# A change to a kernel

A Trainium2 kernel in Tile for eight cores. Each change is traced through the code before it is run; then its result is given, and at the end why.

## The inputs

From the reference program:

~~~python
kernel_name = 'mk_decoder_postln_d1_seqx_r4_b66292'
~~~

The reference program's inputs, by name, type and shape, before any split over the cores:

~~~text
x: bfloat16 [8, 512, 256]
ctx_1024: bfloat16 [8, 512, 256]
mask_Bx16xSxS2_ff0: bfloat16 [8, 16, 512, 512]
L0_attn_Wq_amp: bfloat16 [256, 256]
L0_attn_Wk_amp: bfloat16 [256, 256]
L0_attn_Wq_phi: bfloat16 [256, 256]
L0_attn_Wk_phi: bfloat16 [256, 256]
L0_attn_Wv: bfloat16 [256, 256]
L0_attn_Wo: bfloat16 [256, 256]
L0_attn_score_log_scale: bfloat16 [16]
L0_xattn_W_q: bfloat16 [256, 512]
L0_xattn_W_k: bfloat16 [256, 512]
L0_xattn_W_v: bfloat16 [256, 256]
L0_xattn_W_o: bfloat16 [256, 256]
L0_xattn_lambda_q1: bfloat16 [16, 16]
L0_xattn_lambda_k1: bfloat16 [16, 16]
L0_xattn_lambda_q2: bfloat16 [16, 16]
L0_xattn_lambda_k2: bfloat16 [16, 16]
L0_xattn_rms_scale: bfloat16 [16]
L0_ffn_w_router: bfloat16 [256]
L0_ffn_w_block: bfloat16 [256, 256]
~~~

## The kernel

This version passes the check below. Parts that the changes do not touch are left out, as marked.

~~~python
import contextlib
from collections import deque
import concourse.bass as bass
import concourse.tile as tile
from concourse import mybir
F32 = mybir.dt.float32
BF = mybir.dt.bfloat16
I32 = mybir.dt.int32
ACT = mybir.ActivationFunctionType
ALU = mybir.AluOpType
AX = mybir.AxisListType
ET = mybir.EngineType
PI = 3.1415925
# ... lines 14 to 18 left out
        "mask_Bx16xSxS2_ff0": (b, None, None, None),
    }
def bc(ap, n):
    return ap.unsqueeze(len(ap.shape)).broadcast_to(list(ap.shape) + [n])
def kernel(tc, ins, outs):
    nc = tc.nc
    out = outs[0]
    T, V, S, G, D = nc.tensor, nc.vector, nc.scalar, nc.gpsimd, nc.sync
    QB = [(0, 96), (96, 96), (192, 64)]
    with contextlib.ExitStack() as stack:
# ... lines 29 to 35 stand in the diff
        def const(shape, dt, name, tag=None):
            return cp.tile(shape, dt, name=name, tag=tag or name)
        def load_w(key, eng, cols):
            t = const([128, 2, cols], BF, "w_" + key)
            eng.dma_start(out=t[:], in_=ins[key].rearrange("(b p) d -> p b d", p=128))
            return t
        x_sb = const([128, 4, 256], BF, "x_sb")
        lsl = const([128, 16], BF, "lsl")
        S.dma_start(out=lsl[:], in_=ins["L0_attn_score_log_scale"][:].partition_broadcast(128))
        D.dma_start(out=x_sb[:], in_=ins["x"][0].rearrange("(t p) d -> p t d", p=128))
        w_qa = load_w("L0_attn_Wq_amp", S, 256)
        w_ka = load_w("L0_attn_Wk_amp", D, 256)
        w_qp = load_w("L0_attn_Wq_phi", S, 256)
        w_kp = load_w("L0_attn_Wk_phi", D, 256)
        S.preload_act_table_set("exp_and_others")
        w_v = load_w("L0_attn_Wv", D, 256)
        ctx_sb = const([128, 4, 256], BF, "ctx_sb")
        D.dma_start(out=ctx_sb[:], in_=ins["ctx_1024"][0].rearrange("(t p) d -> p t d", p=128))
        xw_k = load_w("L0_xattn_W_k", D, 512)
        w_o = load_w("L0_attn_Wo", D, 256)
        xw_v = load_w("L0_xattn_W_v", D, 256)
        xw_q = load_w("L0_xattn_W_q", D, 512)
        lams = const([128, 4, 256], BF, "lams")
        for i, key in enumerate(("lambda_q1", "lambda_k1", "lambda_q2", "lambda_k2")):
            D.dma_start(out=lams[:, i, :], in_=ins["L0_xattn_" + key][:, :].flatten().partition_broadcast(128))
        rms = const([128, 16], BF, "rms")
        D.dma_start(out=rms[:], in_=ins["L0_xattn_rms_scale"][:].partition_broadcast(128))
        xw_o = load_w("L0_xattn_W_o", D, 256)
# ... lines 64 to 73 stand in the diff
        S.activation(esl[:], lsl[:], ACT.Exp)
        tri = const([128, 128], BF, "tri")
        G.memset(tri[:], 1.0)
        G.affine_select(out=tri[:], in_=tri[:], compare_op=ALU.is_ge, fill=0.0, base=0,
                        pattern=[[1, 128]], channel_multiplier=-1)
        identf = const([128, 128], F32, "identf")
        G.tensor_copy(identf[:], ident[:])
        vaug = const([128, 4, 16, 17], BF, "vaug")
        xv = const([128, 4, 2, 16, 17], BF, "xv")
        V.memset(vaug[:, :, :, 16:17], 1.0)
        V.memset(xv[:, :, :, :, 16:17], 1.0)
        onesf = const([128, 128], F32, "onesf")
        V.memset(onesf[:], 1.0)
        onesb = const([128, 1], BF, "onesb")
        V.memset(onesb[:], 1.0)
        mhalf = const([128, 16], F32, "mhalf")
        V.memset(mhalf[:], -0.5)
        mov = [const([128, 4, 2, 256], BF, f"mov{j}") for j in range(4)]
        tie = const([128, 2, 256], F32, "tie")
        def transpose_w(dst, w, ev):
            pt = ps.tile([128, 2, 256], BF, name="ptw", tag="ms")
            for i in range(2):
                for b in range(2):
# ... lines 97 to 103 stand in the diff
            for i in range(2):
                for b in range(2):
                    T.transpose(pt[:, i, b * 128:(b + 1) * 128], src[:, tp * 2 + b, i * 128:(i + 1) * 128], ident[:])
            (S.copy if ev == "a" else V.tensor_copy)(dst[:, :, tp * 256:(tp + 1) * 256], pt[:])
        def proj(j0, tp):
            p = ps.tile([128, 2, 512], F32, name="pj", tag="sc")
            for t2 in range(2):
                tb = tp * 2 + t2
                for ib in range(2):
# ... lines 113 to 126 stand in the diff
        rq = const([128, 4, 32], F32, "rq")
        def rsqrt_dve(y, v, n, shape=None):
            nv = wp.tile([128, n], F32, name="nw_v")
            t = wp.tile([128, n], F32, name="nw_t")
            V.tensor_scalar(nv[:], v, -0.5, None, op0=ALU.mult)
            V.tensor_single_scalar(t[:].bitcast(I32), v.bitcast(I32), 1, op=ALU.logical_shift_right)
            V.tensor_scalar(y.bitcast(I32), t[:].bitcast(I32), -1, 0x5F3759DF, op0=ALU.mult, op1=ALU.add)
            for _ in range(3):
                V.tensor_tensor(t[:], y, y, op=ALU.mult)
                V.tensor_tensor(t[:], t[:], nv[:], op=ALU.mult)
                V.scalar_tensor_tensor(y, t[:], 1.5, y, op0=ALU.add, op1=ALU.mult)
        def norm_sq(tp, eng):
            sl = slice(tp * 2, tp * 2 + 2)
            af = amp[:, sl, :].rearrange("p t f -> p (t f)")
            eng.tensor_tensor(sq[:, sl].rearrange("p t h d -> p (t h d)"), af, af, op=ALU.mult)
            eng.tensor_tensor(sq8[:, sl], sq[:, sl, :, 0:8], sq[:, sl, :, 8:16], op=ALU.add)
        def norm_rs(tp):
            sl = slice(tp * 2, tp * 2 + 2)
            v = wp.tile([128, 64], F32, name="nrm_v")
            V.tensor_reduce(out=ss[:, sl, :], in_=sq8[:, sl], axis=AX.X, op=ALU.add)
            V.tensor_scalar(v[:], ss[:, sl, :].rearrange("p t h -> p (t h)"), 1.0 / 16, 1e-6, op0=ALU.mult, op1=ALU.add)
            rsqrt_dve(rq[:, sl, :].rearrange("p t h -> p (t h)"), v[:], 64)
            V.scalar_tensor_tensor(rq[:, sl, 0:16], rq[:, sl, 0:16], 0.25,
                                   esl[:].unsqueeze(1).broadcast_to([128, 2, 16]), op0=ALU.mult, op1=ALU.mult)
        def norm_an(tp, eng):
            sl = slice(tp * 2, tp * 2 + 2)
            eng.tensor_tensor(an[:, sl].rearrange("p t (h d) -> p (t h) d", d=16),
                              amp[:, sl, :].rearrange("p t (h d) -> p (t h) d", d=16),
                              bc(rq[:, sl, :].rearrange("p t h -> p (t h)"), 16), op=ALU.mult)
        def prod(tp, s, src):
            sl = slice(tp * 2, tp * 2 + 2)
            V.tensor_tensor(qk[:, sl, :, s, :].rearrange("p t h d -> p (t h) d"),
                            an[:, sl, :].rearrange("p t (h d) -> p (t h) d", d=16),
                            src[:, sl, :].rearrange("p t (h d) -> p (t h) d", d=16), op=ALU.mult)
        def qk_tr(tp, cg):
            pt = ps.tile([128, 2, 2, 2, 128], BF, name="ptqk", tag="ms")
            for a in range(2):
                for b in range(2):
                    c = a * 4 + cg * 2 + b
                    for t in range(2):
# ... lines 167 to 172 stand in the diff
        def vproj(tb):
            p = ps.tile([128, 256], F32, name="pv", tag="ms")
# ... lines 175 to 180 stand in the diff
        transpose_w(wT[:, :, 3, :], w_ka, "v")
        pa0 = proj(2, 0)
        transpose_x(xT, x_sb, 1)
        pa1 = proj(2, 1)
        S.activation(amp[:, 0:2, :], pa0[:], ACT.Softplus)
        transpose_w(wT[:, :, 0, :], w_qp, "v")
        transpose_w(wT[:, :, 1, :], w_kp, "v")
        S.activation(amp[:, 2:4, :], pa1[:], ACT.Softplus)
# ... lines 189 to 229 stand in the diff
        woT = const([128, 2, 256], BF, "woT")
        xwo = const([128, 2, 256], BF, "xwo")
        nlam = const([128, 16], F32, "nlam")
        nswr = const([128, 1], F32, "nswr")
        wbc = const([128, 2, 256], BF, "wbc")
        bg = deque()
        def pow_half(dst, src, scale, n):
            tmp = wp.tile([128, 16], F32, name="rst")
            G.tensor_scalar(tmp[:, 0:n], src, scale, 1e-5, op0=ALU.mult, op1=ALU.add)
            G.tensor_tensor(dst, tmp[:, 0:n], mhalf[:, 0:n], op=ALU.pow)
        ov = {}
        cur = {}
        def self_units(hf):
            res = []
            o = wp.tile([128, 2, 256], BF, name="oself")
            ov["s", hf] = o
            step = 2 if hf == 0 else 1
            for g in range(2):
                for h0 in range(g * 8, g * 8 + 8, step):
                    res.append(self_unit(hf, g, h0, h0 == g * 8, h0 + step == g * 8 + 8, o))
            return res
        def self_unit(hf, g, h0, first, last, o):
            st = {}
            def scores():
                sp = st["sp"] = ps.tile([128, 2, 512], F32, name="sps", tag="sc")
                if hf == 0:
                    for kb, off in ((0, 0), (1, 256)):
# ... lines 257 to 284 stand in the diff
                pr = st["pr"]
                if first:
                    cur["av"] = ps.tile([128, 2, 8, 17], F32, name="avs", tag="av")
                a = cur["av"]
                fl = [first]
                def mm(outp, l, r, stop):
                    T.matmul(outp, l, r, start=fl[0], stop=stop, skip_group_check=True)
                    fl[0] = False
                if hf == 0:
                    for i in range(2):
                        for qb, kb, o_ in ((0, 0, 0), (1, 0, 128), (1, 1, 256)):
                            mm(a[:, qb, h0 + i - g * 8, :], pr[:, i, o_:o_ + 128], vaug[:, kb, h0 + i, :], qb == kb)
                else:
                    for qb, kb, o_ in ((0, 0, 0), (0, 1, 256), (0, 2, 512), (1, 0, 128), (1, 1, 384), (1, 2, 640), (1, 3, 768)):
                        mm(a[:, qb, h0 - g * 8, :], pr[:, o_:o_ + 128], vaug[:, kb, h0, :], kb == qb + 2)
                if last:
                    rr = rself[:, hf, g]
                    V.reciprocal(rr, a[:, :, :, 16])
                    V.tensor_tensor(o[:, :, g * 128:(g + 1) * 128].rearrange("p q (h d) -> p q h d", d=16),
# ... lines 304 to 310 stand in the diff
            def f1():
                pt = ps.tile([128, 2, 2, 128], BF, name="pt3", tag="ms")
                for ib in range(2):
                    for qb in range(2):
                        T.transpose(pt[:, ib, qb, :], o[:, qb, ib * 128:(ib + 1) * 128], ident[:])
                oT = st["oT"] = wp.tile([128, 2, 256], BF, name="oT")
                V.tensor_copy(oT[:], pt[:].rearrange("p a b c -> p a (b c)"))
            def f2():
                p = st["p"] = ps.tile([128, 2, 256], F32, name="po", tag="ms")
                first = True
                for qb in range(2):
                    T.matmul(p[:, qb, :], ident[:], x_sb[:, hf * 2 + qb, :], start=first, stop=False, skip_group_check=True)
                    first = False
                    for ib in range(2):
                        T.matmul(p[:, qb, :], st["oT"][:, ib, qb * 128:(qb + 1) * 128], woT[:, ib, :], start=False,
# ... lines 326 to 333 left out
            def f3():
                for i in range(2):
                    V.tensor_scalar(x1[:, hf * 2 + i, :], st["p"][:, i, :], st["mv"][:, i, 0:1], st["rs"][:, i:i + 1],
                                    op0=ALU.subtract, op1=ALU.mult)
                V.tensor_copy(x1b[:, sl, :], x1[:, sl, :])
            def f4():
                pt = ps.tile([128, 2, 2, 128], BF, name="pt4", tag="ms")
                for ib in range(2):
                    for qb in range(2):
                        T.transpose(pt[:, ib, qb, :], x1b[:, hf * 2 + qb, ib * 128:(ib + 1) * 128], ident[:])
                x1T = st["x1T"] = wp.tile([128, 2, 256], BF, name="x1T")
                V.tensor_copy(x1T[:], pt[:].rearrange("p a b c -> p a (b c)"))
                st["qz"] = wp.tile([128, 4, 256], BF, name="qz")
            def f5(cc):
                def f():
                    p = ps.tile([128, 2, 256], F32, name="pq", tag="ms")
                    for i in range(2):
                        c = cc * 2 + i
                        for ib in range(2):
                            T.matmul(p[:, i, :], xw_q[:, ib, c * 128:(c + 1) * 128], st["x1T"][:, ib, :], start=(ib == 0), stop=(ib == 1))
                    V.tensor_scalar(st["qz"][:, cc * 2:cc * 2 + 2, :], p[:], 0.25, None, op0=ALU.mult)
                return f
# ... lines 356 to 371 stand in the diff
        mload = deque((hf, h) for hf in range(2) for h in heads)
        def load_mask():
            if not mload:
                return
            hf, h = mload.popleft()
            t = mp.tile([128, 3, 512], BF, name="mst")
            mst[hf, h] = t
            v = msrc[0, h, hf * 256:(hf + 1) * 256, :]
            D.dma_start(out=t[0:96, 0:2, :], in_=v[0:192, :].rearrange("(b p) k -> p b k", p=96))
            D.dma_start(out=t[0:96, 2, :], in_=v[160:256, :])
            c, j = divmod(h, 4)
            D.dma_start(out=t[96:128, :, :], in_=kT[32 * j:32 * j + 32, c, :].unsqueeze(1).broadcast_to([32, 3, 512]))
        def x_units(hf):
            o = wp.tile([128, 2, 256], BF, name="ox")
            ov["x", hf] = o
            return [x_unit(hf, cp2, j, kb, o) for cp2 in range(2) for j in range(4) for kb in range(4)]
        def x_unit(hf, cp2, j, kb, o):
            st = {}
            def scores():
                sp = st["sp"] = ps.tile([128, 2, 2, 256], F32, name="spx", tag="sc")
                for i in range(2):
                    c = cp2 * 2 + i
                    for b, (off, n) in enumerate(QB):
# ... lines 395 to 400 stand in the diff
                pr = st["pr"] = pp.tile([128, 2, 2, 256], BF, name="prX", tag="pr")
                S.activation(pr[:], st["sp"][:], ACT.Exp)
            def av():
                pr = st["pr"]
                if kb == 0:
                    cur["avx"] = ps.tile([128, 2, 2, 2, 17], F32, name="avx", tag="av")
                a = cur["avx"]
                first = kb == 0
                for i in range(2):
                    c = cp2 * 2 + i
                    for s in range(2):
                        for qb in range(2):
                            T.matmul(a[:, qb, i, s, :], pr[:, i, s, qb * 128:(qb + 1) * 128], xv[:, kb, s, 4 * c + j, :],
                                     start=first, stop=(kb == 3), skip_group_check=True)
                            first = False
                if kb == 3:
                    x_norm(a)
            def x_norm(a):
                rr = rx[:, hf, cp2, j]
# ... lines 420 to 429 left out
                V.tensor_reduce(out=s4[:], in_=dsq[:], axis=AX.X, op=ALU.add)
                r4 = wp.tile([128, 4], F32, name="r4")
                pow_half(r4[:], s4[:], 1.0 / 16, 4)
                def fin():
                    V.tensor_tensor(o[:].rearrange("p q (c j d) -> p q c j d", c=4, j=4)[:, :, cp2 * 2:cp2 * 2 + 2, j, :],
                                    d[:].rearrange("p (q h) d -> p q h d", q=2), bc(r4[:].rearrange("p (q h) -> p q h", q=2), 16), op=ALU.mult)
                    if j == 3:
                        fx = fin_x[hf]
                        if cp2 == 0:
                            bg.append(fx["half0"])
# ... lines 440 to 446 stand in the diff
        def x_finish(hf):
            sl = slice(hf * 2, hf * 2 + 2)
            st = {}
            def tr(ib):
                pt = ps.tile([128, 2, 128], BF, name="pt5", tag="ms")
                for qb in range(2):
                    T.transpose(pt[:, qb, :], ov["x", hf][:, qb, ib * 128:(ib + 1) * 128], ident[:])
                V.tensor_copy(st["oT"][:, ib, :], pt[:].rearrange("p a b -> p (a b)"))
            def half0():
                st["oT"] = wp.tile([128, 2, 256], BF, name="oT")
                tr(0)
            def g1():
                tr(1)
            def g2():
                oT = st["oT"]
                p = st["p"] = ps.tile([128, 2, 256], F32, name="po", tag="ms")
                pT = st["pT"] = ps.tile([128, 2, 256], F32, name="poT", tag="ms")
                first = True
                for qb in range(2):
                    for src in (x1b, x1lo):
                        T.matmul(p[:, qb, :], ident[:], src[:, hf * 2 + qb, :], start=first, stop=False, skip_group_check=True)
                        first = False
                first = True
                for eb in range(2):
                    for qb in range(2):
                        T.matmul(pT[:, eb, qb * 128:(qb + 1) * 128], x1b[:, hf * 2 + qb, eb * 128:(eb + 1) * 128], ident[:],
                                 start=first, stop=False, skip_group_check=True)
                        first = False
                for ib in range(2):
                    for qb in range(2):
                        T.matmul(p[:, qb, :], oT[:, ib, qb * 128:(qb + 1) * 128], xwo[:, ib, :], start=False, stop=(ib == 1), skip_group_check=True)
                for ib in range(2):
                    for eb in range(2):
                        T.matmul(pT[:, eb, :], xwo[:, ib, eb * 128:(eb + 1) * 128], oT[:, ib, :], start=False, stop=(ib == 1), skip_group_check=True)
                s6 = wp.tile([128, 2, 6], F32, name="lnst")
                mv = st["mv"] = wp.tile([128, 2, 2], F32, name="lnmv")
                rs = st["rs"] = wp.tile([128, 2], F32, name="lnrs")
                for i in range(2):
                    V.bn_stats(s6[:, i, :], p[:, i, :])
                    V.bn_aggr(mv[:, i, :], s6[:, i, :])
                pow_half(rs[:], mv[:, :, 1], 1.0, 2)
                raw = st["raw"] = wp.tile([128, 2], F32, name="raw")
                for i in range(2):
                    scr = wp.tile([128, 256], F32, name="scr", bufs=1)
                    V.scalar_tensor_tensor(scr[:], p[:, i, :], 1.0, wr[:], op0=ALU.mult, op1=ALU.mult, accum_out=raw[:, i:i + 1])
                xrT = st["xrT"] = wp.tile([128, 2, 256], BF, name="xrT")
                (S.copy if hf == 1 else V.tensor_copy)(xrT[:], pT[:])
            def g3():
                p, mv, rs = st["p"], st["mv"], st["rs"]
                raw = st["raw"]
                V.scalar_tensor_tensor(raw[:], mv[:, :, 0], nswr[:], raw[:], op0=ALU.mult, op1=ALU.add)
                V.tensor_tensor(sc[:, sl], raw[:], rs[:], op=ALU.mult)
                dg = wp.tile([128, 2, 128], F32, name="dg", bufs=1)
                for i in range(2):
                    V.tensor_scalar(dg[:, i, :], identf[:], sc[:, hf * 2 + i:hf * 2 + i + 1], None, op0=ALU.mult)
                st["dg"] = dg
                for i in range(2):
                    V.tensor_scalar(x2[:, hf * 2 + i, :], p[:, i, :], mv[:, i, 0:1], rs[:, i:i + 1], op0=ALU.subtract, op1=ALU.mult)
            def g4():
                pb = st["pb"] = ps.tile([128, 256], F32, name="pb", tag="ms")
                for i in range(2):
                    T.matmul(pb[:, i * 128:(i + 1) * 128], onesf[:], st["dg"][:, i, :], start=True, stop=True)
                ph = ps.tile([128, 2, 256], F32, name="ph", tag="ms")
                for qb in range(2):
                    for ib in range(2):
                        T.matmul(ph[:, qb, :], st["xrT"][:, ib, qb * 128:(qb + 1) * 128], wbc[:, ib, :], start=(ib == 0), stop=(ib == 1))
# ... lines 513 to 515 left out
                        V.tensor_scalar(h[:, i, :], ph[:, i, :], st["rs"][:, i:i + 1], None, op0=ALU.mult)
                else:
                    st["ph"] = ph
                t2 = wp.tile([128, 2], F32, name="t2")
                r2 = wp.tile([128, 2], F32, name="r2")
                G.tensor_tensor(t2[:], st["rs"][:], st["rs"][:], op=ALU.mult)
                G.tensor_tensor(t2[:], t2[:], st["mv"][:, :, 1], op=ALU.mult)
                pow_half(r2[:], t2[:], 4.0, 2)
                for i in range(2):
                    G.tensor_scalar(yb[:, hf * 2 + i, :], x2[:, hf * 2 + i, :], 2.0, r2[:, i:i + 1], op0=ALU.mult, op1=ALU.mult)
            def own(rk):
                for i in range(2):
                    cmp = wp.tile([128, 256], F32, name="cmp", bufs=1)
                    V.scalar_tensor_tensor(cmp[:], st["pb"][:], sc[:, hf * 2 + i:hf * 2 + i + 1], tie[:, i, :], op0=ALU.subtract,
                                           op1=ALU.is_gt, accum_out=rk[:, i:i + 1])
# ... lines 531 to 537 stand in the diff
                    for i in range(2):
                        S.activation(g[:, i, :], st["ph"][:, i, :], ACT.Gelu_apprx_tanh, scale=st["rs"][:, i:i + 1])
            def ln3():
                g = st["g"]
                z = wp.tile([128, 2, 256], F32, name="z", tag="z")
                s6 = wp.tile([128, 2, 6], F32, name="lnst")
                mv = wp.tile([128, 2, 2], F32, name="lnmv")
                rs = wp.tile([128, 2], F32, name="lnrs")
                nb = wp.tile([128, 2], F32, name="lnnb")
                (G if hf == 0 else V).tensor_tensor(z[:], g[:], x2[:, sl, :], op=ALU.add)
                for i in range(2):
                    V.bn_stats(s6[:, i, :], z[:, i, :])
                    V.bn_aggr(mv[:, i, :], s6[:, i, :])
# ... lines 551 to 561 stand in the diff
            return lambda: transpose_x(ctxT, ctx_sb, tp)
        def k_proj(c):
            def f():
                p = ps.tile([128, 512], F32, name="pk", tag="ms")
                for ib in range(2):
                    T.matmul(p[:], xw_k[:, ib, c * 128:(c + 1) * 128], ctxT[:, ib, :], start=(ib == 0), stop=(ib == 1))
                V.tensor_copy(kT[:, c, :], p[:])
            return f
        def xv_proj(tb):
            def f():
                p = ps.tile([128, 256], F32, name="pxv", tag="ms")
                for ib in range(2):
                    T.matmul(p[:], ctxT[:, ib, tb * 128:(tb + 1) * 128], xw_v[:, ib, :], start=(ib == 0), stop=(ib == 1))
                V.tensor_copy(xv[:, tb, 0, :, 0:16], p[:].rearrange("p (h d) -> p h d", d=16))
                G.tensor_tensor(xv[:, tb, 1, :, 0:16], xv[:, tb, 0, :, 0:16], bc(nlam[:], 16), op=ALU.mult)
            return f
        def lam():
            lp = wp.tile([128, 2, 256], F32, name="lp", tag="z")
            l2 = wp.tile([128, 2, 16], F32, name="l2")
            lv = lams[:].rearrange("p (a b) c -> p a b c", b=2)
            G.tensor_tensor(lp[:], lv[:, :, 0, :], lv[:, :, 1, :], op=ALU.mult)
            V.tensor_reduce(out=l2[:], in_=lp[:].rearrange("p a (h d) -> p a h d", d=16), axis=AX.X, op=ALU.add)
            S.activation(l2[:], l2[:], ACT.Exp)
            V.tensor_tensor(nlam[:], l2[:, 1, :], l2[:, 0, :], op=ALU.subtract)
            V.tensor_scalar(nlam[:], nlam[:], -0.8, None, op0=ALU.add)
        def wo_scale():
            rrow = wp.tile([128, 128], F32, name="rrow", bufs=1)
            G.tensor_tensor(rrow[:].rearrange("p (a d) -> p a d", d=16), rms[:].unsqueeze(1).broadcast_to([128, 8, 16]),
# ... lines 590 to 592 left out
            V.tensor_scalar(xwo[:], xw_o[:], rcol[:], 0.2, op0=ALU.mult, op1=ALU.mult)
        def wb_center():
            pm = ps.tile([128, 256], F32, name="pm", tag="ms")
            for ib in range(2):
                T.matmul(pm[:], ones256[:], w_b[:, ib, :], start=(ib == 0), stop=(ib == 1))
            for ib in range(2):
                V.tensor_tensor(wbc[:, ib, :], w_b[:, ib, :], pm[:], op=ALU.subtract)
            V.tensor_reduce(out=nswr[:], in_=wr[:], axis=AX.X, op=ALU.add)
            V.tensor_scalar(nswr[:], nswr[:], -1.0, None, op0=ALU.mult)
        ones256 = const([128, 128], BF, "ones256")
        G.memset(ones256[:], 1.0 / 256)
        def mk_tie():
            G.memset(tie[:], 0.0)
# ... lines 606 to 650 stand in the diff
        g1, g2, g3, g4 = f1["steps"]
        f0["gelu"]()
        g1()
        g2()
        g3()
        g4()
        f1["gelu"]()
        f0["ln3"]()
        pb = f1["st"]["pb"]
        rAB = wp.tile([128, 2], F32, name="rAB")
        rBB = wp.tile([128, 2], F32, name="rBB")
        cab = cp.tile([128, 2, 256], BF, name="cab")
        for i in range(2):
            V.tensor_scalar(cab[:, i, :], pb[:], sc[:, i:i + 1], None, op0=ALU.is_gt)
            V.tensor_reduce(out=rAB[:, i:i + 1], in_=cab[:, i, :], axis=AX.X, op=ALU.add)
        pc = ps.tile([128, 2], F32, name="pc", tag="av")
        for b in range(2):
            for i in range(2):
                T.matmul(pc[:, b:b + 1], cab[:, i, b * 128:(b + 1) * 128], onesb[:], start=(b == 0 and i == 0), stop=(i == 1), skip_group_check=True)
        f1["own"](rBB)
        f1["ln3"]()
        sel = cp.tile([128, 4], F32, name="sel")
        V.tensor_tensor(rAB[:], rAB[:], rAA[:], op=ALU.add)
        V.tensor_scalar(sel[:, 0:2], rAB[:], 383.5, None, op0=ALU.is_lt)
        V.scalar_tensor_tensor(sel[:, 2:4], rBB[:], 127.5, pc[:], op0=ALU.subtract, op1=ALU.is_lt)
        y = cp.tile([128, 4, 256], BF, name="y")
# ... lines 677 to 683 stand in the diff
            cc.wait_inc(recv, 16, acquire=[every[:]])
        for r in range(8):
            eng = nc.sync if r % 2 == 0 else nc.scalar
            eng.dma_start(out=out[r].rearrange("(t p) d -> p t d", p=128), in_=every[:, r, :].rearrange("p (t d) -> p t d", t=4))
~~~

## The check

Each version is built for the chip and then run in the instruction-level simulator with its race detector on. The run must end, and the outputs must be finite and agree with the reference within bounds. A version can fail by a data race, a semaphore race, a deadlock, NaN or inf, wrong values, a read of memory that it has not written, or a refusal by the build. The simulator fills memory that was never written with NaN and refuses most reads of bytes that still belong to an earlier tile. Tile gives a tile its slot at its first write; tiles of one tag take their slots in the order in which the code first writes them, while other ready work may be reordered; a deadlock over slots is found when the kernel is built.

## Change 1, to the kernel above

~~~diff
--- before.py
+++ after.py
@@ -29,7 +29,7 @@
         cp = stack.enter_context(tc.sbuf_pool(name="const", bufs=1))
         wp = stack.enter_context(tc.sbuf_pool(name="work", bufs=2))
         pp = stack.enter_context(tc.sbuf_pool(name="pp", bufs=6))
-        mp = stack.enter_context(tc.sbuf_pool(name="mp", bufs=11))
+        mp = stack.enter_context(tc.sbuf_pool(name="mp", bufs=8))
         ps = stack.enter_context(tc.psum_pool(name="ps", bufs=2))
         order = contextlib.ExitStack()
         order.enter_context(tc.manual_schedule(engines={ET.PE, ET.Activation, ET.DVE, ET.Pool, ET.SP}))
@@ -64,10 +64,14 @@
         wr = const([128, 256], BF, "wr")
         D.dma_start(out=wr[:], in_=ins["L0_ffn_w_router"][:].partition_broadcast(128))
         w_b = load_w("L0_ffn_w_block", D, 256)
+        qp = const([128, 4, 4, 512], BF, "qp")
+        warm = const([128, 512], BF, "warm")
+        V.memset(warm[:], 0.0)
         ident = const([128, 128], BF, "ident")
         G.memset(ident[:], 0.0)
         G.affine_select(out=ident[:], in_=ident[:], compare_op=ALU.not_equal, fill=1.0, base=0,
                         pattern=[[-1, 128]], channel_multiplier=1)
+        V.memset(qp[:].rearrange("p a b c -> p (a b c)"), 0.0)
         halfpi = const([128, 1], F32, "halfpi")
         V.memset(halfpi[:], PI / 2)
         esl = const([128, 16], F32, "esl")
@@ -97,7 +101,7 @@
                     T.transpose(pt[:, i, b * 128:(b + 1) * 128], w[:, b, i * 128:(i + 1) * 128], ident[:])
             (S.copy if ev == "a" else V.tensor_copy)(dst, pt[:])
         xT = const([128, 2, 512], BF, "xT")
-        wT = const([128, 2, 4, 256], BF, "wT", tag="te")
+        wT = const([128, 2, 4, 256], BF, "wT")
         wvT = const([128, 2, 256], BF, "wvT")
         def transpose_x(dst, src, tp, ev="v"):
             pt = ps.tile([128, 2, 256], BF, name="ptx", tag="ms")
@@ -113,14 +117,13 @@
                     T.matmul(p[:, t2, :], xT[:, ib, tb * 128:(tb + 1) * 128],
                              wT[:, ib, j0:j0 + 2, :].rearrange("p a b -> p (a b)"), start=(ib == 0), stop=(ib == 1))
             return p
-        ph2 = cp.tile([128, 2, 4, 512], F32, name="ph2", tag="big")
+        ph2 = cp.tile([128, 2, 4, 512], F32, name="ph2", tag="p1")
         tph, aph = ph2[:, 0], ph2[:, 1]
-        sn = const([128, 4, 512], BF, "sn", tag="tb")
-        cs = const([128, 4, 512], BF, "cs", tag="tc")
+        pb16 = cp.tile([128, 4, 4, 512], BF, name="pb16", tag="p2")
+        sn, cs, an = pb16[:, 0], pb16[:, 1], pb16[:, 2]
+        sq = pb16[:, 3].rearrange("p t (h d) -> p t h d", d=16)
         amp = const([128, 4, 512], BF, "amp")
-        sq = const([128, 4, 32, 16], BF, "sq", tag="ta")
         sq8 = const([128, 4, 32, 8], BF, "sq8")
-        an = const([128, 4, 512], BF, "an", tag="td")
         qk = const([128, 4, 32, 2, 16], BF, "qk")
         qkT = const([128, 8, 512], BF, "qkT")
         ss = const([128, 4, 32], F32, "ss")
@@ -167,6 +170,9 @@
                         T.transpose(pt[:, a, b, t, :], qk[:, tp * 2 + t, c * 4:c * 4 + 4].rearrange("p h s d -> p (h s d)"), ident[:])
             V.tensor_copy(qkT[:].rearrange("p (a c) t -> p a c t", a=2)[:, :, cg * 2:cg * 2 + 2, tp * 256:(tp + 1) * 256],
                           pt[:].rearrange("p a b t q -> p a b (t q)"))
+            for j in range(4):
+                r = slice(32 * j, 32 * j + 32)
+                V.tensor_copy(qp[r, j, cg * 2:cg * 2 + 2, tp * 256:(tp + 1) * 256], qkT[r, cg * 2:cg * 2 + 2, tp * 256:(tp + 1) * 256])
         def absphi(tp):
             sl = slice(tp * 2, tp * 2 + 2)
             V.tensor_single_scalar(aph[:, sl, :].bitcast(I32), tph[:, sl, :].bitcast(I32), 0x7FFFFFFF, op=ALU.bitwise_and)
@@ -175,6 +181,11 @@
             for ib in range(2):
                 T.matmul(p[:], xT[:, ib, tb * 128:(tb + 1) * 128], wvT[:, ib, :], start=(ib == 0), stop=(ib == 1))
             V.tensor_copy(vaug[:, tb, :, 0:16], p[:].rearrange("p (h d) -> p h d", d=16))
+        def spin(n):
+            pw = ps.tile([128, 512], F32, name="pw", tag="av")
+            for _ in range(n):
+                T.matmul(pw[:], warm[:, 0:128], warm[:], start=True, stop=True)
+        spin(8)
         transpose_x(xT, x_sb, 0)
         transpose_w(wT[:, :, 2, :], w_qa, "a")
         S.preload_act_table_set("softplus")
@@ -189,41 +200,34 @@
         S.preload_act_table_set("silu_and_others")
         norm_sq(0, V)
         norm_sq(1, G)
-        for j in range(4):
-            m = mov[j]
-            G.memset(m[96:128].rearrange("p a b c -> p (a b c)"), 0.0)
-            mi = m[0:96].rearrange("p a b c -> p (a b) c")
-            G.tensor_copy(mi[:, :, 0:96], ident[0:96, 0:96].unsqueeze(1).broadcast_to([96, 8, 96]))
-            G.tensor_copy(mi[:, :, 96:192], ident[0:96, 0:96].unsqueeze(1).broadcast_to([96, 8, 96]))
-            G.tensor_copy(mi[:, :, 192:256], ident[0:96, 32:96].unsqueeze(1).broadcast_to([96, 8, 64]))
         pp0 = proj(0, 0)
         pp1 = proj(0, 1)
         norm_rs(0)
         S.activation(tph[:, 0:2, :], pp0[:], ACT.Tanh)
+        S.activation(tph[:, 2:4, :], pp1[:], ACT.Tanh)
+        S.activation(sn[:, 0:2, :], tph[:, 0:2, :], ACT.Sin, scale=PI)
         absphi(0)
+        S.activation(cs[:, 0:2, :], aph[:, 0:2, :], ACT.Sin, scale=-PI, bias=halfpi[:])
+        S.activation(sn[:, 2:4, :], tph[:, 2:4, :], ACT.Sin, scale=PI)
         norm_an(0, V)
-        transpose_w(wvT[:], w_v, "v")
-        S.activation(sn[:, 0:2, :], tph[:, 0:2, :], ACT.Sin, scale=PI)
-        S.activation(cs[:, 0:2, :], aph[:, 0:2, :], ACT.Sin, scale=-PI, bias=halfpi[:])
-        vproj(0)
-        vproj(1)
-        S.activation(tph[:, 2:4, :], pp1[:], ACT.Tanh)
+        absphi(1)
+        S.activation(cs[:, 2:4, :], aph[:, 2:4, :], ACT.Sin, scale=-PI, bias=halfpi[:])
         prod(0, 1, sn)
         prod(0, 0, cs)
-        absphi(1)
-        S.activation(sn[:, 2:4, :], tph[:, 2:4, :], ACT.Sin, scale=PI)
-        S.activation(cs[:, 2:4, :], aph[:, 2:4, :], ACT.Sin, scale=-PI, bias=halfpi[:])
+        transpose_w(wvT[:], w_v, "v")
         S.preload_act_table_set("exp_and_others")
         qk_tr(0, 0)
+        vproj(0)
         qk_tr(0, 1)
+        vproj(1)
+        norm_rs(1)
+        norm_an(1, G)
         rself = const([128, 2, 2, 2, 8], F32, "rself")
         rx = const([128, 2, 2, 4, 8], F32, "rx")
-        x1 = const([128, 4, 256], F32, "x1", tag="td")
+        xf = cp.tile([128, 4, 4, 256], F32, name="xf", tag="p1")
+        x1, x2, yb, dy = xf[:, 0], xf[:, 1], xf[:, 2], xf[:, 3]
         x1b = const([128, 4, 256], BF, "x1b")
-        x1lo = const([128, 4, 256], BF, "x1lo", tag="te")
-        x2 = const([128, 4, 256], F32, "x2", tag="tc")
-        yb = const([128, 4, 256], F32, "yb", tag="ta")
-        dy = const([128, 4, 256], F32, "dy", tag="tb")
+        x1lo = const([128, 4, 256], BF, "x1lo")
         sc = const([128, 4], F32, "sc")
         ctxT = const([128, 2, 512], BF, "ctxT")
         kT = const([128, 4, 512], BF, "kT")
@@ -257,28 +261,30 @@
                         n = 256 - 128 * kb
                         for i in range(2):
                             c, j = divmod(h0 + i, 4)
-                            r = slice(32 * j, 32 * j + 32)
-                            T.matmul(sp[:, i, off:off + n], qkT[r, 4 + c, kb * 128:(kb + 1) * 128],
-                                     qkT[r, c, kb * 128:256], start=True, stop=True, tile_position=(32 * j, 0))
+                            T.matmul(sp[:, i, off:off + n], qkT[:, 4 + c, kb * 128:(kb + 1) * 128],
+                                     qp[:, j, c, kb * 128:256], start=True, stop=True)
                 else:
                     c, j = divmod(h0, 4)
-                    r = slice(32 * j, 32 * j + 32)
                     spf = sp[:].rearrange("p a b -> p (a b)")
                     for kb in range(4):
                         off = (0, 256, 512, 768)[kb]
                         n = 128 if kb == 3 else 256
-                        T.matmul(spf[:, off:off + n], qkT[r, 4 + c, kb * 128:(kb + 1) * 128],
-                                 qkT[r, c, 512 - n:512], start=True, stop=True, tile_position=(32 * j, 0))
+                        T.matmul(spf[:, off:off + n], qkT[:, 4 + c, kb * 128:(kb + 1) * 128],
+                                 qp[:, j, c, 512 - n:512], start=True, stop=True)
             def exp():
                 sp = st["sp"]
                 if hf == 0:
                     pr = st["pr"] = pp.tile([128, 2, 384], BF, name="prA", tag="pr")
                     S.activation(pr[:], sp[:, :, 0:384], ACT.Exp)
+                else:
+                    pr = st["pr"] = pp.tile([128, 896], BF, name="prB", tag="pr")
+                    S.activation(pr[:], sp[:].rearrange("p a b -> p (a b)")[:, 0:896], ACT.Exp)
+            def post():
+                pr = st["pr"]
+                if hf == 0:
                     dv = pr[:].rearrange("p i (b q) -> p i b q", q=128)[:, :, 0::2, :]
                     V.tensor_tensor(dv, dv, tri[:].unsqueeze(1).unsqueeze(1).broadcast_to([128, 2, 2, 128]), op=ALU.mult)
                 else:
-                    pr = st["pr"] = pp.tile([128, 896], BF, name="prB", tag="pr")
-                    S.activation(pr[:], sp[:].rearrange("p a b -> p (a b)")[:, 0:896], ACT.Exp)
                     dv = pr[:].rearrange("p (b q) -> p b q", q=128)[:, 4:7:2, :]
                     G.tensor_tensor(dv, dv, tri[:].unsqueeze(1).broadcast_to([128, 2, 128]), op=ALU.mult)
             def av():
@@ -304,7 +310,7 @@
                                     a[:, :, :, 0:16], bc(rr, 16), op=ALU.mult)
                     if g == 1:
                         bg.extend(self_finish(hf, o))
-            return scores, exp, av, 3
+            return scores, exp, post, av, 3
         def self_finish(hf, o):
             sl = slice(hf * 2, hf * 2 + 2)
             st = {}
@@ -356,16 +362,16 @@
             def f6():
                 ov["q", hf] = st["qz"]
                 if hf == 0:
-                    load_mov(0)
+                    for j in range(4):
+                        load_mov(0, j)
                 for t in range(hf * 2, hf * 2 + 2):
                     G.tensor_tensor(x1lo[:, t, :], x1[:, t, :], x1b[:, t, :], op=ALU.subtract)
-            return [f1, f2, f3, f4, f5(0), f5(1), f6]
-        def load_mov(hf):
+            return [f1, None, f2, None, None, f3, None, None, f4, None, f5(0), f5(1), f6]
+        def load_mov(hf, j):
             qz = ov["q", hf]
-            for j in range(4):
-                for s in range(2):
-                    r = 32 * j + 16 * s
-                    D.dma_start(out=mov[j][96 + 16 * s:112 + 16 * s, :, s, :], in_=qz[r:r + 16, :, :])
+            for s in range(2):
+                r = 32 * j + 16 * s
+                D.dma_start(out=mov[j][96 + 16 * s:112 + 16 * s, :, s, :], in_=qz[r:r + 16, :, :])
         msrc = ins["mask_Bx16xSxS2_ff0"]
         mst = {}
         heads = [4 * (2 * cp2 + i) + j for cp2 in range(2) for j in range(4) for i in range(2)]
@@ -395,6 +401,8 @@
                         T.matmul(sp[:, i, :, off:off + n], mst[hf, 4 * c + j][:, b, kb * 128:(kb + 1) * 128],
                                  mov[j][:, c, :, off:off + n], start=True, stop=True)
                 if kb == 3:
+                    if hf == 0 and cp2 == 1:
+                        load_mov(1, j)
                     load_mask()
                     load_mask()
             def exp():
@@ -440,7 +448,7 @@
                         else:
                             bg.extend(fx["rest"])
                 bg.append(fin)
-            return scores, exp, av, 2
+            return scores, exp, None, av, 2
         ra = const([128, 4], F32, "ra")
         rb = const([128, 4], F32, "rb")
         rAA = const([128, 2], F32, "rAA")
@@ -531,7 +539,7 @@
             def g5():
                 own(rAA)
             def gelu():
-                g = st["g"] = wp.tile([128, 2, 256], F32, name="gl")
+                g = st["g"] = wp.tile([128, 2, 256], F32, name="gl", bufs=1)
                 if hf == 0:
                     S.activation(g[:], st["h"][:], ACT.Gelu_apprx_tanh)
                 else:
@@ -551,11 +559,11 @@
                 pow_half(rs[:], mv[:, :, 1], 1.0, 2)
                 G.tensor_tensor(nb[:], mv[:, :, 0], rs[:], op=ALU.mult)
                 G.tensor_scalar(nb[:], nb[:], -1.0, None, op0=ALU.mult)
-                ya = wp.tile([128, 2, 256], F32, name="ya")
+                ya = wp.tile([128, 2, 256], F32, name="ya", bufs=1)
                 for i in range(2):
                     S.activation(ya[:, i, :], z[:, i, :], ACT.Identity, scale=rs[:, i:i + 1], bias=nb[:, i:i + 1])
                 G.tensor_tensor(dy[:, sl, :], ya[:], yb[:, sl, :], op=ALU.subtract)
-            return dict(half0=half0, rest=[g1, g2, g3, g4, g5] if hf == 0 else [], steps=(g1, g2, g3, g4), st=st, own=own,
+            return dict(half0=half0, rest=[g1, None, g2, None, None, g3, None, None, g4, g5] if hf == 0 else [], steps=(g1, g2, g3, g4), st=st, own=own,
                         gelu=gelu, ln3=ln3)
         fin_x = [x_finish(0), x_finish(1)]
         def ctx_t(tp):
@@ -606,45 +614,63 @@
             for t in range(2):
                 G.affine_select(out=tie[:, t, :], in_=tie[:, t, :], compare_op=ALU.is_ge, fill=-1e-37, base=-128 * t,
                                 pattern=[[1, 256]], channel_multiplier=-1)
+        def mk_mov():
+            m = mov[0]
+            V.memset(m[96:128].rearrange("p a b c -> p (a b c)"), 0.0)
+            mi = m[0:96].rearrange("p a b c -> p (a b) c")
+            V.tensor_copy(mi[:, :, 0:96], ident[0:96, 0:96].unsqueeze(1).broadcast_to([96, 8, 96]))
+            V.tensor_copy(mi[:, :, 96:192], ident[0:96, 0:96].unsqueeze(1).broadcast_to([96, 8, 96]))
+            V.tensor_copy(mi[:, :, 192:256], ident[0:96, 32:96].unsqueeze(1).broadcast_to([96, 8, 64]))
+            for j in range(1, 4):
+                D.dma_start(out=mov[j][:].rearrange("p a b c -> p (a b c)"), in_=m[:].rearrange("p a b c -> p (a b c)"))
         bg.extend([
-            lambda: norm_rs(1), lambda: norm_an(1, G), lambda: vproj(2), lambda: vproj(3),
-            lambda: (prod(1, 1, sn), prod(1, 0, cs)), lambda: qk_tr(1, 0), lambda: qk_tr(1, 1),
-            ctx_t(0), ctx_t(1), lam, k_proj(0), k_proj(1), lambda: [load_mask() for _ in range(4)],
-            lambda: transpose_w(woT[:], w_o, "v"), k_proj(2), k_proj(3), lambda: [load_mask() for _ in range(7)],
-            wo_scale, xv_proj(0), xv_proj(1), xv_proj(2), xv_proj(3),
+            lambda: vproj(2), lambda: vproj(3), None,
+            lambda: (prod(1, 1, sn), prod(1, 0, cs)), None, lambda: qk_tr(1, 0), lambda: qk_tr(1, 1),
+            ctx_t(0), ctx_t(1), lambda: transpose_w(woT[:], w_o, "v"), k_proj(0), k_proj(1),
+            lambda: [load_mask() for _ in range(4)], mk_mov, k_proj(2), k_proj(3), lambda: [load_mask() for _ in range(4)],
+            lam, wo_scale, xv_proj(0), xv_proj(1), xv_proj(2), xv_proj(3),
         ])
         late_bg = [wb_center, mk_tie]
         pend = deque()
+        posts = deque()
         slot = [0]
         def run(units, rate):
             for u in units:
-                scores, exp, av, lag = u
+                scores, exp, post, av, lag = u
                 scores()
                 exp()
+                if post is not None:
+                    posts.append((slot[0], post))
                 pend.append((slot[0], av, lag))
-                while pend and slot[0] - pend[0][0] >= pend[0][2]:
-                    pend.popleft()[1]()
-                for _ in range(rate):
-                    if bg:
-                        bg.popleft()()
-                slot[0] += 1
+                advance(rate)
+        def advance(rate):
+            while posts and slot[0] - posts[0][0] >= 2:
+                posts.popleft()[1]()
+            while pend and slot[0] - pend[0][0] >= pend[0][2]:
+                pend.popleft()[1]()
+            for _ in range(rate):
+                step()
+            slot[0] += 1
+        def step():
+            if bg:
+                f = bg.popleft()
+                if f is not None:
+                    f()
         def flush_bg():
             while bg:
-                bg.popleft()()
+                step()
         run(self_units(0), 1)
         run(self_units(1), 2)
         if ("q", 0) not in ov:
             flush_bg()
         assert ("q", 0) in ov
         xa = x_units(0)
-        run(xa[:2], 1)
+        run(xa[:8], 1)
         bg.extend(late_bg)
-        run(xa[2:], 1)
-        flush_bg()
-        load_mov(1)
+        run(xa[8:], 1)
         run(x_units(1), 1)
         while pend:
-            pend.popleft()[1]()
+            advance(1)
         S.preload_act_table_set("gelu_apprx_tanh_and_others")
         flush_bg()
         f0, f1 = fin_x
@@ -677,7 +703,7 @@
         for t in range(4):
             V.scalar_tensor_tensor(y[:, t, :], dy[:, t, :], sel[:, t:t + 1], yb[:, t, :], op0=ALU.mult, op1=ALU.add)
         order.close()
-        every = cp.tile([128, 8, 1024], BF, name="every", tag="big")
+        every = cp.tile([128, 8, 1024], BF, name="every", tag="p2")
         with tc.collective(replica_groups=[list(range(8))], shared_outs=[every[:]], sems=1) as cc:
             (recv,) = cc.sems
             cc.remote_dma_broadcast_einops(every[:], y[:].rearrange("p t d -> p (t d)"), remote_sem=recv, repeat="R p f -> S p R f")
~~~

### Trace

1. Hunks in order.
- `mp` goes from 11 to 8 slots of 3072 bytes.
- New `qp` (16 KiB per partition) and `warm` (1 KiB), both zeroed on DVE.
- `wT` loses tag `te`; `ph2` takes tag `p1`; `sn, cs, an, sq` become views of `pb16` (tag `p2`).
- `qk_tr` adds four copies into `qp`; `spin(8)` uses PSUM tag `av`.
- Phase order changes: `norm_rs(1)` and `norm_an(1, G)` move forward, and the `mov` build leaves.
- `x1, x2, yb, dy` become views of `xf` (tag `p1`).
- Self scores contract over 128 rows against `qp`; the triangle multiply becomes `post`.
- `self_finish` returns 13 entries with `None`; `load_mov` takes `j` and is called in x scores.
- `gl` and `ya` get `bufs=1`; `rest` gets `None` entries.
- `mk_mov` joins `bg`; `run` is split into `advance` and `step`; `late_bg` enters after 8 x units.
- `every` takes tag `p2`.

2. Does `qp` give the same scores? `qk_tr` copies rows `32*j:32*j+32` of `qkT[:, cg*2:cg*2+2]` into the same rows of `qp[:, j]`. Chunks 0..3 are the a=0 half, which the score matmul used as the moving operand. The other 96 rows are zero from `V.memset(qp[...], 0.0)`. The K chunk has 128 written, finite rows, so the sum equals the old 32-row one. Start partitions are 0/32/64/96, the same for input and output. Closed.

3. Are the shared slots large enough, and free in time? `ph2` is 2*4*512*4 = 16384 bytes, and `xf` is 4*4*256*4 = 16384. `pb16` is 4*4*512*2 = 16384, and `every` is 8*1024*2 = 16384. The first write of `xf` is `x1` in `f3`, long after the last `Sin` read of `ph2`. `every` follows all uses of `pb16`. Growth is +17 KiB for `qp` and `warm` and +2 KiB from splitting `te`; 9 KiB goes from `mp` and 4 KiB from `gl` and `ya`. The net is about 6 KiB; the full total cannot be formed from the printed lines.

4. `spin`: `warm` is zeroed first. `pw` is one bank, and each matmul has start and stop. Nothing reads it. Its operands are written and legal.

5. Slot arithmetic for `bg`. The initial list has 23 entries. `self_units(0)` is 8 units at slots 0..7, one step each; `qk_tr(1, 1)` is entry 7, at slot 6. `self_units(1)` is 16 units at slots 8..23, two steps each, so its first scores have their `qp` columns. The last hf=0 unit (slot 7, lag 3) runs `av` at slot 10 and adds 13 entries, 24..36. Entry 36, `f6`, runs at slot 21. The assertion on `("q", 0)` holds, and `bg` is empty before slot 24.

6. Is `mov` initialised before `load_mov(0, j)`? `mk_mov` is entry 14 and `f6` is entry 36. The DMA copies to `mov[1..3]` and the later row writes overlap, which Tile tracks. Closed.

7. Masks: 4 + 4 loads fill 8 slots. The first eight heads are 0,4,1,5,2,6,3,7, so c is 0 or 1, and `k_proj(0)`, `k_proj(1)` precede them. Each kb == 3 comes after the last matmuls reading two tiles and then loads two. The SP queue waits only on earlier work. Closed.

8. `load_mov(1, j)` needs `ov["q", 1]`. The last hf=1 unit is slot 23, so its `av` is at slot 26, and `self_finish(1)` enters there. Steps are one per slot: `f1` 26, `None` 27, `f2` 28, two `None`, `f3` 31, two `None`, `f4` 34, `None` 35, `f5(0)` 36, `f5(1)` 37, `f6` 38. The first call is at cp2=1, j=0, kb=3, which is slot 24+16+3 = 43. It is set in time, and that unit is the last hf=0 reader of `mov[j]`. Closed.

9. What do those thirteen entries do to `fin`? Group j of cp2=0 has kb=3 at slot 24+4j+3, and its `av` calls `x_norm` two slots later: 29, 33, 37, 41. `x_norm` ends with `bg.append(fin)`. At slot 29 the remaining `self_finish` entries, through `f6` at 38, are ahead. `fin` for j=0 therefore runs at slot 39, behind `x_norm` for j=1 (33) and j=2 (37). `fin` reads `d` and `r4` of its own group, so three groups must be live when j=2 is normalised.

10. How many were live before? There `late_bg` took slots 26 and 27, the seven entries took 28..34, and `fin` j=0 ran at 35, ahead of `x_norm` j=2 at 37. Two live groups sufficed. The extra `None` entries create the third.

11. `r4 = wp.tile([128, 4], F32, name="r4")` has the pool's `bufs=2`. The j=2 write is on Pool (`G.tensor_tensor(dst, ...)`) and waits for `fin` j=0 on DVE. DVE needs no later Pool result between `x_norm` j=2 and slot 39, because `f6` only issues `x1lo` on Pool. `r4` alone is a stall, not a cycle.

12. `d` differs: it must be written before `V.tensor_reduce(out=s4[:], in_=dsq[:], ...)` and is read by `V.tensor_tensor(... d[:] ...)` in `fin`. If it has two slots, as `r4` does, its j=2 write waits for `fin` j=0. Written on DVE, it stands ahead of that `fin` in the same manually ordered queue. Written on Pool, it holds up the j=2 `tensor_reduce`, which stands ahead on DVE. Either closes a cycle. The allocation of `d` is in left-out lines 420 to 429, so its slot count is not shown; `wp` gives 2 by default, and every override printed for `wp` lowers it to 1.

13. Later `fin` entries: for hf=0, cp2=1, j=3, `fin` runs at 57 and adds ten `rest` entries at 58..67. hf=1 `x_norm` runs at 61, 65, 69; `fin` j=0 runs at 68, before 69. Two slots suffice there, so the only overrun is in cp2=0 of hf=0.

14. `gl` with one slot: `f1["gelu"]` on ScalarE waits for the `z` add of `f0["ln3"]`, which is on Pool for hf=0. That add needs only the first `g` and `x2`, and Pool's earlier work does not need the second gelu. No cycle. `ya` is written and read inside one `ln3`.

15. `post` is drained at lag 2 and `av` at lag 3, so the triangle multiply precedes the read of `pr`; six `pp` slots cover the lag. `while pend: advance(1)` raises `slot[0]`, so it ends.

16. Values, reads and masks trace clean. The one place where demand outgrows two slots is `x_norm` j=2 at slot 37 against `fin` j=0 at slot 39, on work tiles that pass through DVE in order. With the pool's default of two slots for `d`, this is a certain slot cycle found at the build. The doubt is the unprinted allocation. The forecast is a deadlock.

Verdict before the run: it deadlocks (chance of passing: 24 in 100).

### Result

The version was refused by the build.

~~~text
ValueError: Not enough space for pool "mp" with 24 kb per partition, max_allocated=0 in MemoryType.SB. There was 21.78125 kb per partition left
Pool allocated at kernel.py:41
~~~

## Trying a fix

The message gives `mp` a need of 24 kb per partition, its 8 slots of 3 KiB, and 21.78125 kb left: 2.21875 too few. Step 3 left the total open, but its growth stands: `qp` 16, `warm` 1 and the split of `te` 2, less 9 from `mp` and 4 from `gl` and `ya`, is 6 KiB. `qp` outgrew the spare room. A repair must free 2272 bytes. `sq8` (2048 bytes) is dead after `norm_rs(1)`, so `x1lo`, also 2048, can follow it; `warm` is dead after `spin(8)`, so `woT`, also 1024, can follow it. Both keep eight masks and `qp`. The fault of steps 9 to 12 would likely show next: `fin` falls behind `x_norm`. Putting it at the front of `bg` drains each group at once.

~~~diff
--- before.py
+++ after.py
@@ -228,9 +228,9 @@
         x1, x2, yb, dy = xf[:, 0], xf[:, 1], xf[:, 2], xf[:, 3]
         x1b = const([128, 4, 256], BF, "x1b")
-        x1lo = const([128, 4, 256], BF, "x1lo")
+        x1lo = const([128, 4, 256], BF, "x1lo", tag="sq8")
         sc = const([128, 4], F32, "sc")
         ctxT = const([128, 2, 512], BF, "ctxT")
         kT = const([128, 4, 512], BF, "kT")
-        woT = const([128, 2, 256], BF, "woT")
+        woT = const([128, 2, 256], BF, "woT", tag="warm")
         xwo = const([128, 2, 256], BF, "xwo")
         nlam = const([128, 16], F32, "nlam")
@@ -448,5 +448,5 @@
                         else:
                             bg.extend(fx["rest"])
-                bg.append(fin)
+                bg.appendleft(fin)
             return scores, exp, None, av, 2
         ra = const([128, 4], F32, "ra")
~~~

The two shared tags free 3072 bytes, leaving 800 spare. Each second tile is first written after the last read of the first in program order, so neither adds a cycle. With `appendleft`, `fin` runs at slots 29, 33, 37 and 41, one group live at a time. That moves `f6` of hf=1 from 38 to 42, still one slot before `load_mov(1, 0)` at 43. The thin margin and the left-out lines are the remaining risk. Chance of passing: 80 in 100.

The patched version passed the check.

The pass confirms that the tags for `x1lo` and `woT` free enough space, and the patch cures the refusal; it was not run on a chip. No run tested `appendleft` alone: it guesses at the left-out allocation of `d`. It gives up the background steps between `x_norm` and `fin`, so DVE waits sooner for Pool's `r4`, and `f6` of hf=1 moves later. Elsewhere, `kT` (4096 bytes) could follow `amp`, last read in `norm_an(1, G)`.

## Why change 1 failed

The rule comes from the message: a pool must fit in what the pools before it leave, or the build refuses. The kernel before held 9,216 bytes more in `mp` and still fitted, with 6,144 - 2,272 = 3,872 bytes spare. That room protected it, and the net growth exceeded it. The tags `p1` and `p2` cost nothing against the old ones.

On a chip. The build refuses this version, so no program exists and nothing reaches a chip.

The trace in hindsight. Step 3 went wrong: "The net is about 6 KiB; the full total cannot be formed from the printed lines." The net was right, but it was never set against the headroom. With about 208 KiB usable on trn2 (Trainium skill, SBUF page), the printed tiles alone come to about 210,274 of about 212,800 bytes. That leaves about 2.5 KiB for tiles whose use is printed, among them `h` with 512 elements per partition, and `d`, `dsq` and `s4`. If each has two buffers of its own and `d` and `dsq` (64 elements each) are float32, these overrun it even with `h` in bfloat16: 2,048 + 1,024 + 32 = 3,104 bytes against about 2,500.

Steps 12 and 16 made a slot cycle the verdict. The message shows none, and the patched version moved `fin` forward in the same run that mended the space, so whether the cycle would occur is not shown. Step 16's "The one place where demand outgrows two slots" is also false: `x_norm` for j=3 at slot 41 precedes `fin` for j=1 at slot 42, because `late_bg` takes slots 40 and 41.

To carry over. When a change makes the SBUF pools larger in all, by a new tile, more slots or a tag no longer shared, add up all printed tiles against the limit of about 208 KiB, and size tiles with unprinted declarations from the slices that use them.
